# Decoder layer: windowed self-attention, cross-attention and a ternary-weight feed-forward

A Trainium2 kernel in raw Bass, and a series of changes to it. Each change is traced through the code, then its result is given.

The kernel takes sixteen sequences of 128 tokens, in eight groups of two, through three phases: `A` is windowed self-attention with rotary positions, `X` is cross-attention to a context, and `C` is a feed-forward layer with ternary weights. Each engine has its own program, and the programs are ordered only by semaphores, most of whose counts grow with the group index. The tensor engine forms products of high and low halves; the scalar engine makes the high halves, exponentials and GELU; the vector engine makes statistics, low halves, maxima and residuals. The pool engine makes `rstd`, rotates queries and keys, scales probabilities and splits weights. Buffers such as `stage`, `vareps`, `rstd`, `xn`, `craw` and `kB` are single and are used again by later groups, so each rewrite depends on a count that covers the last use.

## The inputs

The reference program's inputs, by name, type and shape:

~~~text
x: float32 [16, 128, 256]
ctx_1024: float32 [16, 128, 256]
L0_attn_Wqkv: float32 [256, 1536]
L0_attn_Wout: float32 [512, 256]
L0_xattn_w_q: float32 [1024, 256]
L0_xattn_w_k: float32 [1024, 256]
L0_xattn_w_v: float32 [1024, 256]
L0_xattn_w_o: float32 [256, 1024]
L0_ffn_W_fc: float32 [1024, 256]
L0_ffn_ln_w: float32 [1024]
L0_ffn_ln_b: float32 [1024]
L0_ffn_W_proj: float32 [256, 1024]
~~~

## The kernel

This version passes the check below. Parts that the changes do not touch are left out, as marked.

~~~python
from contextlib import ExitStack
from types import SimpleNamespace
import concourse.bass as bass
from concourse import mybir
F32 = mybir.dt.float32
F32R = mybir.dt.float32r
BF16 = mybir.dt.bfloat16
ALU = mybir.AluOpType
ACT = mybir.ActivationFunctionType
AX_X = mybir.AxisListType.X
P = 128
B, T, D = 16, 128, 256
NB = 2
G = B // NB
GT = NB * T
DC = D // P
HD = 64
H1 = 8
H2 = 16
I1 = H1 * HD
I2 = H2 * HD
F = 1024
FC = F // P
TH = 4
T1 = NB * H1 // TH
T2 = NB * H2 // TH
WP = 8
SCALE = HD ** -0.5
LN_EPS = 1e-5
GAMMA_EPS = 1e-6
def decoder_program(nc, x_d, ctxT_d, wqkv_d, wout_d, wx_d, wfcT_d, wprojT_d, lnw_d, lnb_d, const_d, out_d):
    with ExitStack() as ctx:
        nxt = [nc.sbuf_base + (-nc.sbuf_base) % 32]
        def region(nbytes):
            at = nxt[0]
            nxt[0] = at + nbytes
            return at
        def sb(name, shape, dt=F32, at=None):
            n = 2 if dt == BF16 else 4
            for s in shape[1:]:
                n *= s
            if at is None:
                at = region(n + (-n) % 32)
            return nc.alloc_sbuf_tensor_at(name, shape, dt, offset=at)
        def sem(name):
            return ctx.enter_context(nc.semaphore(name))
# ... lines 47 to 108 left out
        woraw = sb("woraw", [P, I1 // P, D], at=r_2 + 12288)
        w2 = sb("w2", [P, 2, WP, F], F32R, at=r_2)
        assert nxt[0] <= nc.sbuf_usable_end, nxt[0]
        def ps(name):
            return ctx.enter_context(nc.psum_tensor(name, [P, 512], F32))
# ... lines 114 to 119 left out
        ld_w2, ld_ctx, ld_f, st_out = (sem(n) for n in ("ld_w2", "ld_ctx", "ld_f", "st_out"))
        masks_ready, k_zeroed, kB_zeroed, ones_ready = (sem(n) for n in ("masks_ready", "k_zeroed", "kB_zeroed", "ones_ready"))
        w1h_ready, w1l_ready, wo_ready, woh_done = (sem(n) for n in ("w1h_ready", "w1l_ready", "wo_ready", "woh_done"))
        w2_hi, w2_ready = sem("w2_hi"), sem("w2_ready")
        abs_summed, gam_summed, thr_step, tern_neg, tern_ready = (
            sem(n) for n in ("abs_summed", "gam_summed", "thr_step", "tern_neg", "tern_ready"))
        def phase(tag, names):
            return SimpleNamespace(**{n: sem(f"{tag}_{n}") for n in names.split()})
        LN = "stats_done aggr_done vareps_done rstd_ready xn_ready lnt_done xh_ready xl_ready "
        PJ = "pj_ready "
        AT = ("s_ready maxed subbed exped summed rc_ready normed transposed pt_ready av_done oh_ready ol_ready "
              "out_ready resid_done ")
        A = phase("a", LN + PJ + AT + "roped k_step qk_ready")
        A.T, A.U, A.half = T1, 6, T1 // NB
        X = phase("b", LN + PJ + AT + "ch_done cl_ready v_ready q_ready ka_ready kd_ready")
        X.T, X.U, X.half = T2, 12, T2 // NB
        A.v_ready = sem("a_v_ready")
        C = phase("c", LN + PJ + "g_ready gstats_done gaggr_done gvareps_done grstd_ready gscaled gn_ready "
                  "gt_ready hh_ready hl_ready out_ready resid_done")
        C.U = 4
        def bcast(ap, n):
            return ap.unsqueeze(2).to_broadcast([P, ap.shape[1], n])
        def f32(ap):
            return ap.bitcast(F32)
        block = ctx.enter_context(nc.Block())
        @block.sync
        def _(sp):
            x_v = x_d.rearrange("(b t) d -> t b d", t=T)
            sp.dma_start(x_sb[:, 0:NB, :], x_v[:, 0:NB, :]).then_inc(ld_x0, 16)
            sp.dma_start(w1raw[:, :, :], wqkv_d.rearrange("(c p) n -> p c n", p=P)).then_inc(ld_w1, 16)
            sp.dma_start(const[:, :, :], const_d.rearrange("p (k n) -> p k n", k=5)).then_inc(ld_c, 16)
            sp.dma_start(woraw[:, :, :], wout_d.rearrange("(c p) n -> p c n", p=P)).then_inc(ld_wo, 16)
            sp.dma_start(x_sb[:, NB:B, :], x_v[:, NB:B, :]).then_inc(ld_xr, 16)
            sp.dma_start(lnw_bc[:, :], lnw_d.partition_broadcast(P)).then_inc(ld_ln, 16)
            sp.dma_start(lnb_bc[:, :], lnb_d.partition_broadcast(P)).then_inc(ld_ln, 16)
            def w2_load(i):
                sp.wait_ge(w2_ready, i)
                sp.dma_start(stage[:, :], wx_d[bass.ds(i, 1), :, :].rearrange("a p n -> p (a n)")).then_inc(ld_w2, 16)
            with sp.Fori(0, WP) as i:
                w2_load(i)
            ctx_v = ctxT_d.rearrange("(c p) n -> p c n", p=P)
            def ctx_load(n):
                sp.wait_ge(X.cl_ready, n)
                sp.dma_start(craw[:, :, :], ctx_v[:, :, bass.ds(n * GT, GT)]).then_inc(ld_ctx, 16)
            sp.wait_ge(A.qk_ready, 4 * G)
            ctx_load(0)
            sp.wait_ge(A.out_ready, NB * G)
            sp.dma_start(fraw[:, 0, :].rearrange("p (c n) -> p c n", c=DC),
                         wfcT_d.rearrange("(c p) n -> p c n", p=P)).then_inc(ld_f, 16)
            sp.dma_start(fraw[:, 1, :].rearrange("p (c n) -> p c n", c=FC),
                         wprojT_d.rearrange("(c p) n -> p c n", p=P)).then_inc(ld_f, 16)
            with sp.Fori(1, G) as n:
                ctx_load(n)
            out_v = out_d.rearrange("(b t) d -> t b d", t=T)
            with sp.Fori(0, G) as i:
                sp.wait_ge(C.resid_done, i + 1)
                sp.dma_start(out_v[:, bass.ds(NB * i, NB), :], x_sb[:, bass.ds(NB * i, NB), :]).then_inc(st_out, 16)
            sp.wait_ge(st_out, 16 * G)
        @block.tensor
        def _(pe):
            mm = nc.tensor.matmul
            def product(out, lh, ll, rh, rl, first, last):
                mm(out, lh, rh, start=first, stop=False)
                mm(out, lh, rl, start=False, stop=False)
                return mm(out, ll, rh, start=False, stop=last)
            def ln_transposes(ph, n):
                pe.wait_ge(ph.xn_ready, n + 1)
                for b in range(NB):
                    for c in range(DC):
                        last = nc.tensor.transpose(ps_x[:, c * GT + b * T:c * GT + (b + 1) * T],
                                                   xn[:, b, c * P:(c + 1) * P], ident)
                last.then_inc(ph.lnt_done, 1)
            def unit_bank(freed, n, u):
                done, per_group, count = freed[u]
                pe.wait_ge(done, n * per_group + count)
                return ps_p[u % 2]
            a_freed = [(A.roped, 4, 0), (A.v_ready, 2, 0), (A.roped, 4, 1), (A.roped, 4, 2), (A.roped, 4, 3),
                       (A.v_ready, 2, 1)]
            x_freed = [(X.v_ready, 4, 0), (X.v_ready, 4, 0), (X.v_ready, 4, 1), (X.v_ready, 4, 2),
# ... lines 199 to 201 left out
            def tr(ph, i, t):
                pe.wait_ge(ph.normed, i * ph.T + t + 1)
                pe.wait_ge(ph.pt_ready, i * ph.T + t)
                for h in range(TH):
                    last = nc.tensor.transpose(ps_t[:, h * P:(h + 1) * P],
                                               prob[:, t % 4, h * P:(h + 1) * P], ident)
                last.then_inc(ph.transposed, 1)
# ... lines 209 to 218 left out
            def project_out(ph, i, b, wh, wl, nj):
                pe.wait_ge(ph.ol_ready, i * ph.T + (b + 1) * ph.half)
                for j in range(nj):
                    last = product(ps_x[:, b * D:(b + 1) * D], oh[:, b, j, :], ol[:, b, j, :], wh(j), wl(j),
                                   j == 0, j == nj - 1)
                last.then_inc(ph.out_ready, 1)
            def a_lnt(n):
                if not isinstance(n, int) or n >= 2:
                    pe.wait_ge(A.resid_done, n - 1)
                ln_transposes(A, n)
            def a_qk(n, c, u):
                bank = unit_bank(a_freed, n, u)
                pe.wait_ge(A.xl_ready, n + 1)
                for ab in range(2):
                    col = (2 * c + ab) * P
                    for d in range(DC):
                        last = product(bank[:, ab * GT:(ab + 1) * GT], w1h[:, d, col:col + P], w1l[:, d, col:col + P],
                                       xh[:, d, :], xl[:, d, :], d == 0, d == DC - 1)
                last.then_inc(A.pj_ready, 1)
            def a_v(n, b, u):
                bank = unit_bank(a_freed, n, u)
                for d in range(DC):
                    last = product(bank[:, :], xh[:, d, b * T:(b + 1) * T], xl[:, d, b * T:(b + 1) * T],
                                   w1h[:, d, 2 * I1:], w1l[:, d, 2 * I1:], d == 0, d == DC - 1)
                last.then_inc(A.pj_ready, 1)
            def a_s(i, t):
                b, hg = t // A.half, t % A.half
                pe.wait_ge(A.subbed, i * T1 + max(t - 1, 0))
                pe.wait_ge(A.qk_ready, 4 * i + 4)
                mm(ps_s[t % 2][:, :], ident_b[:, :], mask_w[:, :, :], start=True, stop=False)
                for ab in range(2):
                    last = mm(ps_s[t % 2][:, :], qA[:, hg, ab, b * T:(b + 1) * T], kA[:, hg, ab, b, :, :],
                              start=False, stop=ab == 1)
                last.then_inc(A.s_ready, 1)
            def a_out(i, b):
                project_out(A, i, b, lambda j: woh[:, j, :], lambda j: wol[:, j, :], I1 // P)
# ... lines 255 to 298 left out
            def wx(k, piece, lo, hi):
                return w2[:, k, piece, lo:hi]
            def b_lnt(n):
                if isinstance(n, int) and n == 0:
                    pe.wait_ge(A.resid_done, G)
                else:
                    pe.wait_ge(X.resid_done, n - 1)
                ln_transposes(X, n)
            def b_pairs(n, c, u, base, src_h, src_l, ready):
# ... lines 308 to 316 left out
            def b_q(n, c, u):
                b_pairs(n, c, u, 0, xh, xl, X.xl_ready)
            def b_k(n, c, u):
                b_pairs(n, c, u, 2, ch, cl, X.cl_ready)
            def b_v(n, b, s, u):
                bank = unit_bank(x_freed, n, u)
                pe.wait_ge(X.cl_ready, n + 1)
                for d in range(DC):
                    last = product(bank[:, :], ch[:, d, b * T:(b + 1) * T], cl[:, d, b * T:(b + 1) * T],
                                   wx(0, 4 + d, s * 512, s * 512 + 512), wx(1, 4 + d, s * 512, s * 512 + 512),
                                   d == 0, d == DC - 1)
                last.then_inc(X.pj_ready, 1)
            def b_s(i, t):
                b, q = t // X.half, t % X.half
                pe.wait_ge(X.subbed, i * T2 + max(t - 1, 0))
                pe.wait_ge(X.q_ready, 4 * i + 4)
                pe.wait_ge(X.ka_ready, 2 * i + 2)
                pe.wait_ge(X.kd_ready, 2 * i + 2)
                mm(ps_s[t % 2][:, :], ident_b[:, :], mask_c[:, :, :], start=True, stop=False)
                for s in range(2):
                    pair = 2 * q + s
                    last = mm(ps_s[t % 2][:, s * 2 * P:(s + 1) * 2 * P], qB[:, pair, b * T:(b + 1) * T],
                              kB[:, pair, b, :, :], start=False, stop=s == 1)
                last.then_inc(X.s_ready, 1)
            def b_out(i, b):
                project_out(X, i, b, lambda j: wx(0, 6 + j // 4, j % 4 * D, j % 4 * D + D),
                            lambda j: wx(1, 6 + j // 4, j % 4 * D, j % 4 * D + D), I2 // P)
            pe.wait_ge(w2_ready, WP)
            b_lnt(0)
            b_v(0, 0, 0, 0)
# ... lines 347 to 353 left out
            def gamma_total():
                pe.wait_ge(abs_summed, 4)
                pe.wait_ge(ones_ready, 1)
                mm(ps_x[:, 0:4], ones_t[:, :], asum[:, :], start=True, stop=True).then_inc(gam_summed, 1)
            def b_step(i, n):
                b_s(i, 0)
                b_s(i, 1)
                if n is not None:
                    b_lnt(n)
                else:
                    pe.wait_ge(X.resid_done, G - 1)
                    gamma_total()
                b_s(i, 2)
                b_s(i, 3)
                pe.wait_ge(X.v_ready, 4 * i + 4)
                for t in range(4):
                    tr(X, i, t)
                    b_s(i, t + 4)
                    if t:
                        av(X, i, t - 1, vB)
                tr(X, i, 4)
                av(X, i, 3, vB)
                if n is not None:
                    b_v(n, 0, 0, 0)
                    b_v(n, 0, 1, 1)
                tr(X, i, 5)
                av(X, i, 4, vB)
                if n is not None:
                    b_q(n, 0, 2)
                    b_q(n, 1, 3)
                tr(X, i, 6)
                av(X, i, 5, vB)
                if n is not None:
                    b_q(n, 2, 4)
                    b_q(n, 3, 5)
                    pe.wait_ge(X.xl_ready, n + 1)
                else:
                    pe.wait_ge(thr_step, 1)
                b_out(i, 0)
                tr(X, i, 7)
                av(X, i, 6, vB)
                if n is not None:
                    b_k(n, 0, 6)
                    b_k(n, 1, 7)
                av(X, i, 7, vB)
                if n is not None:
                    b_k(n, 2, 8)
                    b_k(n, 3, 9)
                    b_v(n, 1, 0, 10)
                    b_v(n, 1, 1, 11)
                b_out(i, 1)
            with pe.Fori(0, G - 1) as i:
                b_step(i, i + 1)
            b_step(G - 1, None)
            def c_fc(n, b, s):
                u = 2 * b + s
                bank = unit_bank(c_freed, n, u)
                pe.wait_ge(C.xl_ready, n + 1)
                for d in range(DC):
                    w = wfc[:, d, s * 512:(s + 1) * 512]
                    mm(bank[:, :], xh[:, d, b * T:(b + 1) * T], w, start=d == 0, stop=False)
                    last = mm(bank[:, :], xl[:, d, b * T:(b + 1) * T], w, start=False, stop=d == DC - 1)
                last.then_inc(C.pj_ready, 1)
            def c_tr(i, b):
                pe.wait_ge(C.gn_ready, NB * i + b + 1)
                pe.wait_ge(C.hl_ready, 2 * (NB * i + b))
                for j in range(FC):
                    last = nc.tensor.transpose(ps_s[j // 4][:, j % 4 * P:(j % 4 + 1) * P],
                                               g[:, b, j * P:(j + 1) * P], ident)
                last.then_inc(C.gt_ready, 1)
            def c_out(i, b):
                pe.wait_ge(C.hl_ready, 2 * (NB * i + b + 1))
                pe.wait_ge(C.resid_done, i)
                for j in range(FC):
                    mm(ps_o[0][:, b * D:(b + 1) * D], hTh[:, b, j, :], wpj[:, j, :], start=j == 0, stop=False)
                    last = mm(ps_o[0][:, b * D:(b + 1) * D], hTl[:, b, j, :], wpj[:, j, :], start=False, stop=j == FC - 1)
                last.then_inc(C.out_ready, 1)
            def c_lnt(n):
                if isinstance(n, int) and n == 0:
                    pe.wait_ge(X.resid_done, G)
                else:
                    pe.wait_ge(C.xl_ready, n)
                ln_transposes(C, n)
            c_lnt(0)
            pe.wait_ge(tern_ready, 4)
            for b in range(NB):
                for s in range(2):
                    c_fc(0, b, s)
            def c_step(i, n):
# ... lines 443 to 453 left out
                c_out(i, 1)
            with pe.Fori(0, G - 1) as i:
                c_step(i, i + 1)
            c_step(G - 1, None)
        @block.scalar
        def _(act):
            def copy(out, in_):
                return nc.scalar.activation(out, in_, ACT.Copy)
            def x_hi(ph, n):
                act.wait_ge(ph.lnt_done, n + 1)
                act.wait_ge(ph.pj_ready, n * ph.U)
                copy(xh[:, :, :], ps_x[:, :].rearrange("p (c n) -> p c n", c=DC)).then_inc(ph.xh_ready, 1)
            def exp(ph, i, t):
                act.wait_ge(ph.subbed, i * ph.T + t + 1)
                nc.scalar.activation(prob[:, t % 4, :], prob[:, t % 4, :], ACT.Exp, scale=SCALE).then_inc(ph.exped, 1)
            def pt_copy(ph, i, t):
                act.wait_ge(ph.transposed, i * ph.T + t + 1)
                act.wait_ge(ph.av_done, i * ph.T + max(t - 1, 0))
                copy(probT[:, t % 2, :], ps_t[:, :]).then_inc(ph.pt_ready, 1)
            def o_hi(ph, i, t):
                b, q = t // ph.half, t % ph.half
                act.wait_ge(ph.av_done, i * ph.T + t + 1)
                act.wait_ge(ph.out_ready, NB * i)
                copy(oh[:, b, 2 * q:2 * q + 2, :],
                     ps_o[t % 2][:, 0:2 * P].rearrange("p (j n) -> p j n", j=2)
                     ).then_inc(ph.oh_ready, 1)
            def a_v(n, b, u):
                act.wait_ge(A.pj_ready, n * A.U + u + 1)
                if not (isinstance(n, int) and n == 0):
                    act.wait_ge(A.av_done, (n - 1) * T1 + (b + 1) * A.half)
                copy(vA[:, b, :], ps_p[u % 2][:, :]).then_inc(A.v_ready, 1)
# ... lines 485 to 489 left out
            def a_step(i, n):
# ... lines 491 to 506 left out
                if n is not None:
                    a_v(n, 1, 5)
            with act.Fori(0, G - 1) as i:
                a_step(i, i + 1)
            a_step(G - 1, None)
            def ctx_hi(n):
                act.wait_ge(ld_ctx, 16 * (n + 1))
                act.wait_ge(X.pj_ready, n * X.U)
                copy(ch[:, :, :], craw[:, :, :]).then_inc(X.ch_done, 1)
            def b_v(n, b, s, u):
                act.wait_ge(X.pj_ready, n * X.U + u + 1)
                if isinstance(n, int) and n == 0:
                    act.wait_ge(A.av_done, T1 * G)
                else:
                    act.wait_ge(X.av_done, (n - 1) * T2 + (b + 1) * X.half)
                copy(vB[:, b, s * 512:(s + 1) * 512], ps_p[u % 2][:, :]).then_inc(X.v_ready, 1)
            def b_q(n, c, u):
                act.wait_ge(X.pj_ready, n * X.U + u + 1)
                act.wait_ge(X.s_ready, n * T2)
                copy(qB[:, 2 * c:2 * c + 2, :], ps_p[u % 2][:, :].rearrange("p (j n) -> p j n", j=2)
                     ).then_inc(X.q_ready, 1)
            def b_k(n, c, u):
                act.wait_ge(X.pj_ready, n * X.U + u + 1)
                act.wait_ge(X.s_ready, n * T2)
                for h in range(2):
                    r = slice(HD * h, HD * h + HD)
                    last = copy(kB[r, 2 * c:2 * c + 2, :, h, :],
                                ps_p[u % 2][r, :].rearrange("p (j b n) -> p j b n", j=2, b=NB))
                last.then_inc(X.ka_ready, 1)
            ctx_hi(0)
            x_hi(X, 0)
            b_v(0, 0, 0, 0)
            b_v(0, 0, 1, 1)
            for c in range(4):
                b_q(0, c, 2 + c)
            act.wait_ge(kB_zeroed, 2)
            b_k(0, 0, 6)
            b_k(0, 1, 7)
            b_v(0, 1, 0, 10)
            b_v(0, 1, 1, 11)
            def abs_sums():
                act.wait_ge(ld_f, 32)
                for k in range(4):
                    if k:
                        act.wait_ge(abs_summed, k)
                    nc.scalar.activation(stage[:, :], fraw[:, k // 2, k % 2 * F:(k % 2 + 1) * F], ACT.Abs,
                                         accum_out=asum[:, k:k + 1]).then_inc(abs_summed, 1)
            def b_step(i, n):
                if n is None:
                    abs_sums()
                exp(X, i, 0)
                exp(X, i, 1)
                if n is not None:
                    x_hi(X, n)
                    ctx_hi(n)
                exp(X, i, 2)
                exp(X, i, 3)
                pt_copy(X, i, 0)
                for t in range(3):
                    exp(X, i, t + 4)
                    pt_copy(X, i, t + 1)
                    o_hi(X, i, t)
                exp(X, i, 7)
                pt_copy(X, i, 4)
                o_hi(X, i, 3)
                if n is not None:
                    b_v(n, 0, 0, 0)
                    b_v(n, 0, 1, 1)
                pt_copy(X, i, 5)
                o_hi(X, i, 4)
                if n is not None:
                    b_q(n, 0, 2)
                    b_q(n, 1, 3)
                pt_copy(X, i, 6)
                o_hi(X, i, 5)
                if n is not None:
                    b_q(n, 2, 4)
                    b_q(n, 3, 5)
                pt_copy(X, i, 7)
                o_hi(X, i, 6)
                if n is not None:
                    b_k(n, 0, 6)
                    b_k(n, 1, 7)
                o_hi(X, i, 7)
                if n is not None:
                    b_v(n, 1, 0, 10)
                    b_v(n, 1, 1, 11)
            with act.Fori(0, G - 1) as i:
                b_step(i, i + 1)
            b_step(G - 1, None)
            def c_gelu(n, b):
                for s in range(2):
                    u = 2 * b + s
                    act.wait_ge(C.pj_ready, n * C.U + u + 1)
                    if isinstance(n, int) and n == 0:
                        act.wait_ge(X.av_done, T2 * G)
                    else:
                        act.wait_ge(C.gt_ready, NB * (n - 1) + b + 1)
                    nc.scalar.activation(g[:, b, s * 512:(s + 1) * 512], ps_p[u % 2][:, :], ACT.Gelu
                                         ).then_inc(C.g_ready, 1)
            def c_hi(i, b):
                act.wait_ge(C.gt_ready, NB * i + b + 1)
                act.wait_ge(C.out_ready, max(i - 1, 0) * NB + b + 1 if isinstance(i, int) else (i - 1) * NB + b + 1
                            ) if not (isinstance(i, int) and i == 0) else act.wait_ge(X.s_ready, T2 * G)
                for s in range(2):
                    copy(hTh[:, b, 4 * s:4 * s + 4, :], ps_s[s][:, :].rearrange("p (j n) -> p j n", j=4)
                         ).then_inc(C.hh_ready, 1)
# ... lines 614 to 616 left out
            def c_step(i, n):
                if n is not None:
                    x_hi(C, n)
                c_hi(i, 0)
                if n is not None:
                    c_gelu(n, 0)
                c_hi(i, 1)
                if n is not None:
                    c_gelu(n, 1)
            c_step(0, 1)
            with act.Fori(1, G - 1) as i:
                c_step(i, i + 1)
            c_step(G - 1, None)
        @block.vector
        def _(dve):
            tt = nc.vector.tensor_tensor
            def x_stats(ph, n):
                for b in range(NB):
                    last = nc.vector.bn_stats(stats[:, b, :], x_sb[:, n * NB + b, :] if isinstance(n, int)
                                              else x_sb[:, bass.ds(n * NB + b, 1), :].rearrange("p a d -> p (a d)"))
                last.then_inc(ph.stats_done, 1)
                dve.wait_ge(ph.stats_done, n + 1)
                nc.vector.memset(scratch[:, :], 0.0)
                for b in range(NB):
                    last = nc.vector.bn_aggr(mv[:, b, :], stats[:, b, :])
                last.then_inc(ph.aggr_done, 1)
                dve.wait_ge(ph.aggr_done, n + 1)
                nc.vector.tensor_scalar(vareps[:, :], mv[:, :, 1], LN_EPS, None, ALU.add).then_inc(ph.vareps_done, 1)
            def x_norm(ph, n):
                dve.wait_ge(ph.rstd_ready, n + 1)
                dve.wait_ge(ph.lnt_done, n)
                for b in range(NB):
                    last = nc.vector.tensor_scalar(
                        xn[:, b, :], x_sb[:, n * NB + b, :] if isinstance(n, int)
                        else x_sb[:, bass.ds(n * NB + b, 1), :].rearrange("p a d -> p (a d)"),
                        mv[:, b, 0:1], rstd[:, b:b + 1], ALU.subtract, ALU.mult)
                last.then_inc(ph.xn_ready, 1)
            def x_lo(ph, n):
                dve.wait_ge(ph.xh_ready, n + 1)
                tt(xl[:, :, :], ps_x[:, :].rearrange("p (c n) -> p c n", c=DC), f32(xh[:, :, :]), ALU.subtract
                   ).then_inc(ph.xl_ready, 1)
            def max_sub(ph, i, t):
                dve.wait_ge(ph.s_ready, i * ph.T + t + 1)
                s = ps_s[t % 2][:, :].rearrange("p (h k) -> p h k", h=TH)
                nc.vector.reduce_max(mx[:, t % 4, :], s, AX_X).then_inc(ph.maxed, 1)
                dve.wait_ge(ph.maxed, i * ph.T + t + 1)
                if t >= 4:
                    dve.wait_ge(ph.transposed, i * ph.T + t - 3)
                elif not (isinstance(i, int) and i == 0):
                    dve.wait_ge(ph.transposed, (i - 1) * ph.T + ph.T - 3 + t)
                tt(prob[:, t % 4, :].rearrange("p (h k) -> p h k", h=TH), s, bcast(mx[:, t % 4, :], P), ALU.subtract
                   ).then_inc(ph.subbed, 1)
            def row_sum(ph, i, t):
                dve.wait_ge(ph.exped, i * ph.T + t + 1)
                nc.vector.reduce_sum(sm[:, t % 4, :], prob[:, t % 4, :].rearrange("p (h k) -> p h k", h=TH), AX_X
                                     ).then_inc(ph.summed, 1)
                dve.wait_ge(ph.summed, i * ph.T + t + 1)
                nc.vector.reciprocal(rc[:, t % 4, :], sm[:, t % 4, :]).then_inc(ph.rc_ready, 1)
            def o_lo(ph, i, t):
                b, q = t // ph.half, t % ph.half
                dve.wait_ge(ph.oh_ready, i * ph.T + t + 1)
                tt(ol[:, b, 2 * q:2 * q + 2, :],
                   ps_o[t % 2][:, 0:2 * P].rearrange("p (j n) -> p j n", j=2),
                   f32(oh[:, b, 2 * q:2 * q + 2, :]), ALU.subtract).then_inc(ph.ol_ready, 1)
            def resid(ph, i, bank):
                dve.wait_ge(ph.out_ready, NB * i + NB)
                xs = x_sb[:, bass.ds(NB * i, NB), :]
                tt(xs, bank[:, :].rearrange("p (b d) -> p b d", b=NB), xs, ALU.add).then_inc(ph.resid_done, 1)
            def a_rope(n, c, u):
                dve.wait_ge(A.pj_ready, n * A.U + u + 1)
                if c >= 2:
                    dve.wait_ge(A.qk_ready, n * 4 + c - 1)
                else:
                    dve.wait_ge(A.qk_ready, n * 4)
                bank = ps_p[u % 2][:, :].rearrange("p (a n) -> p a n", n=P)
                for dst, tab in ((ropec, cos_t), (ropes, sin_t)):
                    last = tt(dst[:, c % 2, :, :].rearrange("p a (b n) -> p (a b) n", n=P), bank,
                              tab.unsqueeze(1).to_broadcast([P, 4, P]), ALU.mult)
                last.then_inc(A.roped, 1)
            dve.wait_ge(ld_x0, 16)
            x_stats(A, 0)
# ... lines 698 to 737 left out
            a_step(0, 1)
            with dve.Fori(1, G - 1) as i:
                a_step(i, i + 1)
            a_step(G - 1, None)
            def b_k(n, c, u):
                dve.wait_ge(X.pj_ready, n * X.U + u + 1)
                dve.wait_ge(X.s_ready, n * T2)
                for h in range(2):
                    r = slice(HD * h, HD * h + HD)
                    last = nc.vector.tensor_copy(kB[r, 2 * c:2 * c + 2, :, h, :],
                                                 ps_p[u % 2][r, :].rearrange("p (j b n) -> p j b n", j=2, b=NB))
                last.then_inc(X.kd_ready, 1)
            dve.wait_ge(A.resid_done, G)
            x_stats(X, 0)
            x_norm(X, 0)
            dve.wait_ge(A.s_ready, T1 * G)
            nc.vector.memset(kB[0:HD, :, :, 1, :].rearrange("p j b n -> p (j b) n"), 0.0).then_inc(kB_zeroed, 1)
            x_lo(X, 0)
            dve.wait_ge(kB_zeroed, 2)
            b_k(0, 2, 8)
            b_k(0, 3, 9)
            def ternarise():
# ... lines 760 to 762 left out
                dve.wait_ge(thr_step, 1)
                nc.vector.tensor_scalar(thr[:, :], gam[:, :], 1.0 / (D * F), GAMMA_EPS, ALU.mult, ALU.add
                                        ).then_inc(thr_step, 1)
                dve.wait_ge(thr_step, 2)
                nc.vector.tensor_scalar(nthr[:, :], thr[:, :], -0.5, None, ALU.mult).then_inc(thr_step, 1)
                dve.wait_ge(thr_step, 3)
                nc.vector.tensor_scalar(thr[:, :], nthr[:, :], -1.0, None, ALU.mult).then_inc(thr_step, 1)
                dve.wait_ge(thr_step, 4)
                for k in range(4):
                    m = k // 2
                    raw = fraw[:, m, k % 2 * F:(k % 2 + 1) * F]
                    dst = wfc[:, k, :] if m == 0 else wpj[:, 4 * (k - 2):4 * (k - 1), :].rearrange("p j n -> p (j n)")
                    if k:
                        dve.wait_ge(tern_ready, k)
                    nc.vector.tensor_scalar(stage[:, :], raw, nthr[:, m:m + 1], None, ALU.is_lt).then_inc(tern_neg, 1)
                    dve.wait_ge(tern_neg, k + 1)
                    nc.vector.scalar_tensor_tensor(out=dst, in0=raw, scalar=thr[:, m:m + 1], in1=stage[:, :],
                                                   op0=ALU.is_gt, op1=ALU.subtract).then_inc(tern_ready, 1)
            def b_step(i, n):
                if n is not None:
                    x_stats(X, n)
                max_sub(X, i, 0)
                if n is not None:
                    x_norm(X, n)
                max_sub(X, i, 1)
                row_sum(X, i, 0)
                if n is not None:
                    x_lo(X, n)
                for t in range(1, 4):
                    max_sub(X, i, t + 1)
                    row_sum(X, i, t)
                for t in range(4, 7):
                    max_sub(X, i, t + 1)
                    o_lo(X, i, t - 4)
                    row_sum(X, i, t)
                o_lo(X, i, 3)
                row_sum(X, i, 7)
                if n is None:
                    ternarise()
                for t in range(4, 7):
                    o_lo(X, i, t)
                o_lo(X, i, 7)
                if n is not None:
                    b_k(n, 2, 8)
                    b_k(n, 3, 9)
                resid(X, i, ps_x)
            b_step(0, 1)
            with dve.Fori(1, G - 1) as i:
                b_step(i, i + 1)
            b_step(G - 1, None)
            def g_stats(n, b):
                dve.wait_ge(C.g_ready, 2 * (NB * n + b + 1))
# ... lines 815 to 823 left out
            def g_norm(n, b):
                nc.vector.scalar_tensor_tensor(out=g[:, b, :], in0=g[:, b, :], scalar=gmv[:, b, 0:1],
                                               in1=lnw_bc[:, :], op0=ALU.subtract, op1=ALU.mult).then_inc(C.gscaled, 1)
                dve.wait_ge(C.gscaled, NB * n + b + 1)
                dve.wait_ge(C.grstd_ready, NB * n + b + 1)
                nc.vector.scalar_tensor_tensor(out=g[:, b, :], in0=g[:, b, :], scalar=grstd[:, b:b + 1],
                                               in1=lnb_bc[:, :], op0=ALU.mult, op1=ALU.add).then_inc(C.gn_ready, 1)
            def h_lo(i, b):
                for s in range(2):
                    dve.wait_ge(C.hh_ready, 2 * (NB * i + b) + s + 1)
                    tt(hTl[:, b, 4 * s:4 * s + 4, :], ps_s[s][:, :].rearrange("p (j n) -> p j n", j=4),
                       f32(hTh[:, b, 4 * s:4 * s + 4, :]), ALU.subtract).then_inc(C.hl_ready, 1)
            dve.wait_ge(X.resid_done, G)
            dve.wait_ge(ld_ln, 32)
            x_stats(C, 0)
# ... lines 839 to 843 left out
            def c_step(i, n):
# ... lines 845 to 856 left out
                if n is not None:
                    g_norm(n, 1)
            with dve.Fori(0, G - 1) as i:
                c_step(i, i + 1)
            c_step(G - 1, None)
        @block.gpsimd
        def _(pool):
            tt = nc.gpsimd.tensor_tensor
            def x_rstd(ph, n):
                pool.wait_ge(ph.vareps_done, n + 1)
                tt(rstd[:, :], vareps[:, :], neghalf[:, :], ALU.pow).then_inc(ph.rstd_ready, 1)
            def p_norm(ph, i, t):
                pool.wait_ge(ph.rc_ready, i * ph.T + t + 1)
                p = prob[:, t % 4, :].rearrange("p (h k) -> p h k", h=TH)
                tt(p, p, bcast(rc[:, t % 4, :], P), ALU.mult).then_inc(ph.normed, 1)
            def a_rotate(n, c):
                pool.wait_ge(A.roped, 4 * n + c + 1)
                if not (isinstance(n, int) and n == 0):
                    pool.wait_ge(A.s_ready, n * T1)
                mc, ms = ropec[:, c % 2, :, :], ropes[:, c % 2, :, :]
                for ab, op in ((0, ALU.subtract), (1, ALU.add)):
                    if c < 2:
                        last = tt(qA[:, c, ab, :], mc[:, ab, :], ms[:, 1 - ab, :], op)
                    else:
                        for h in range(TH):
                            m = TH * ab + h
                            if m:
                                pool.wait_ge(A.k_step, 14 * n + 7 * (c - 2) + m)
                            else:
                                pool.wait_ge(A.qk_ready, 4 * n + c)
                            r = slice(32 * h, 32 * h + 32)
                            last = tt(kA[r, c - 2, ab, :, h, :],
                                      ropec[r, c % 2, ab, :].rearrange("p (b n) -> p b n", b=NB),
                                      ropes[r, c % 2, 1 - ab, :].rearrange("p (b n) -> p b n", b=NB), op)
                            if m < 2 * TH - 1:
                                last.then_inc(A.k_step, 1)
                last.then_inc(A.qk_ready, 1)
                if c == 3:
                    pool.wait_ge(A.qk_ready, 4 * n + 4)
            def w2_split(i):
                pool.wait_ge(ld_w2, 16 * (i + 1))
                hi, lo = (w2[:, k, bass.ds(i, 1), :].rearrange("p a n -> p (a n)") for k in range(2))
                nc.gpsimd.tensor_copy(hi, stage[:, :]).then_inc(w2_hi, 1)
                pool.wait_ge(w2_hi, i + 1)
                tt(lo, stage[:, :], f32(hi), ALU.subtract).then_inc(w2_ready, 1)
            nc.gpsimd.memset(neghalf[:, :], -0.5)
            nc.gpsimd.memset(kA[:, :, :, :, :, :], 0.0).then_inc(k_zeroed, 1)
            nc.gpsimd.memset(ones_t[:, :], 1.0).then_inc(ones_ready, 1)
            pool.wait_ge(ones_ready, 1)
            pool.wait_ge(k_zeroed, 1)
            x_rstd(A, 0)
            pool.wait_ge(ld_wo, 16)
            nc.gpsimd.tensor_copy(woh[:, :, :], woraw[:, :, :]).then_inc(woh_done, 1)
            pool.wait_ge(woh_done, 1)
            tt(wol[:, :, :], woraw[:, :, :], f32(woh[:, :, :]), ALU.subtract).then_inc(wo_ready, 1)
            for c in range(4):
                a_rotate(0, c)
            pool.wait_ge(w1l_ready, 1)
            pool.wait_ge(wo_ready, 1)
            def a_step(i, n):
                if n is not None:
                    x_rstd(A, n)
                p_norm(A, i, 0)
                p_norm(A, i, 1)
# ... lines 921 to 924 left out
                if n is not None:
                    a_rotate(n, 1)
                    a_rotate(n, 2)
                    a_rotate(n, 3)
                w2_split(i)
            with pool.Fori(0, G - 1) as i:
                a_step(i, i + 1)
            a_step(G - 1, None)
            def ctx_split(n):
                pool.wait_ge(X.pj_ready, n * X.U)
                pool.wait_ge(X.ch_done, n + 1)
                tt(cl[:, :, :], craw[:, :, :], f32(ch[:, :, :]), ALU.subtract).then_inc(X.cl_ready, 1)
            x_rstd(X, 0)
            pool.wait_ge(w2_ready, WP)
            pool.wait_ge(X.rstd_ready, 1)
            pool.wait_ge(A.s_ready, T1 * G)
            nc.gpsimd.memset(kB[HD:P, :, :, 0, :].rearrange("p j b n -> p (j b) n"), 0.0).then_inc(kB_zeroed, 1)
            pool.wait_ge(kB_zeroed, 2)
            ctx_split(0)
            def b_step(i, n):
                if n is not None:
                    x_rstd(X, n)
                for t in range(T2):
                    p_norm(X, i, t)
                    if n is not None and t == 1:
                        ctx_split(n)
            with pool.Fori(0, G - 1) as i:
                b_step(i, i + 1)
            b_step(G - 1, None)
            def g_rstd(n, b):
                pool.wait_ge(C.gvareps_done, NB * n + b + 1)
                tt(grstd[:, b:b + 1], gvareps[:, b:b + 1], neghalf[:, 0:1], ALU.pow).then_inc(C.grstd_ready, 1)
            x_rstd(C, 0)
            g_rstd(0, 0)
            g_rstd(0, 1)
            with pool.Fori(1, G) as n:
                x_rstd(C, n)
                g_rstd(n, 0)
                g_rstd(n, 1)
def _constants():
    import numpy as np
    inv = (1.0 / np.float32(10000.0) ** (np.arange(0, HD, 2, dtype=np.float32) / np.float32(HD))).astype(np.float32)
    ang = (np.arange(T, dtype=np.float32)[None, :] * inv[:, None]).astype(np.float32)
    cos, sin = np.tile(np.cos(ang), (TH, 1)), np.tile(np.sin(ang), (TH, 1))
    q, k = np.arange(T)[:, None], np.arange(T)[None, :]
    window = np.where((k <= q) & (k > q - 64), 0.0, -1e30)
    causal = np.where(k <= q, 0.0, -1e30)
    return np.concatenate([cos, sin, np.eye(P), window, causal], axis=1).astype(np.float32)
def kernel(x, ctx_1024, L0_attn_Wqkv, L0_attn_Wout, L0_xattn_w_q, L0_xattn_w_k, L0_xattn_w_v, L0_xattn_w_o,
           L0_ffn_W_fc, L0_ffn_ln_w, L0_ffn_ln_b, L0_ffn_W_proj):
    import numpy as np
    import concourse.bacc as bacc
    from concourse.bass_utils import run_bass_kernel_spmd
    wqkv = np.asarray(L0_attn_Wqkv)
    qk = wqkv[:, :2 * I1].reshape(D, 2, 2, TH, 2, 32).transpose(0, 1, 2, 4, 3, 5).reshape(D, 2 * I1)
    wqkv = np.concatenate([qk, wqkv[:, 2 * I1:]], axis=1)
    proj = [np.asarray(w).T.reshape(DC, P, I2) for w in (L0_xattn_w_q, L0_xattn_w_k, L0_xattn_w_v)]
# ... lines 982 to 996 left out
    aps = [nc.dram_tensor(k, v.shape, mybir.dt.from_np(v.dtype), kind="ExternalInput").ap() for k, v in arrays.items()]
    out = nc.dram_tensor("out", (B * T, D), F32, kind="ExternalOutput").ap()
# ... lines 999 to 1002 left out
~~~

## The check

Each version is built for the chip and then run in the instruction-level simulator with its race detector on. The run must end, and the outputs must be finite and agree with the reference within bounds. A version can fail by a data race (a PSUM bank conflict among them), a semaphore race, a deadlock, NaN or inf, wrong values, a read of memory that it has not written, or a refusal by the build. The simulator fills memory that was never written with NaN and refuses most reads of bytes that still belong to an earlier tile.

## Change 1, to the kernel above

~~~diff
--- before.py
+++ after.py
@@ -141,6 +141,9 @@
             return ap.unsqueeze(2).to_broadcast([P, ap.shape[1], n])
         def f32(ap):
             return ap.bitcast(F32)
+        def wait_if(engine, semaphore, value):
+            if not isinstance(value, int) or value > 0:
+                engine.wait_ge(semaphore, value)
         block = ctx.enter_context(nc.Block())
         @block.sync
         def _(sp):
@@ -153,13 +156,14 @@
             sp.dma_start(lnw_bc[:, :], lnw_d.partition_broadcast(P)).then_inc(ld_ln, 16)
             sp.dma_start(lnb_bc[:, :], lnb_d.partition_broadcast(P)).then_inc(ld_ln, 16)
             def w2_load(i):
-                sp.wait_ge(w2_ready, i)
+                wait_if(sp, w2_ready, i)
                 sp.dma_start(stage[:, :], wx_d[bass.ds(i, 1), :, :].rearrange("a p n -> p (a n)")).then_inc(ld_w2, 16)
-            with sp.Fori(0, WP) as i:
+            w2_load(0)
+            with sp.Fori(1, WP) as i:
                 w2_load(i)
             ctx_v = ctxT_d.rearrange("(c p) n -> p c n", p=P)
             def ctx_load(n):
-                sp.wait_ge(X.cl_ready, n)
+                wait_if(sp, X.cl_ready, n)
                 sp.dma_start(craw[:, :, :], ctx_v[:, :, bass.ds(n * GT, GT)]).then_inc(ld_ctx, 16)
             sp.wait_ge(A.qk_ready, 4 * G)
             ctx_load(0)
~~~

The change adds a `wait_if` helper that omits a wait whose value is the integer 0, uses it in `w2_load` and `ctx_load`, and issues `w2_load(0)` ahead of a loop that now starts at 1. Two things are to be checked: whether every later load overwrites `stage` only after `w2_ready` counts the preceding split, and whether `ctx_load(0)` writes `craw` only after every earlier use of those bytes.

`w2_load(i)` writes `stage`, and `w2_split(i)` reads it twice, for `hi` and for `lo`. The pool issues the `lo` subtraction only after `pool.wait_ge(w2_hi, i + 1)`, and that subtraction raises `w2_ready`. A count of i therefore covers both reads of pass i - 1. `w2_load(0)` passes the integer 0 and drops a wait that a counter starting at 0 meets at once. In `sp.Fori(1, WP)` the index is a loop value, not an `int`, so loads 1 to 7 each keep `w2_ready` at i.

`ctx_load(0)` also loses only a wait for 0. In front of it stands `sp.wait_ge(A.qk_ready, 4 * G)`, a count of 32: four increments in each of eight groups, the last from `a_rotate(7, 3)`. That line, which is untouched, orders the first write of `craw`. In `sp.Fori(1, G)` the wait remains: `X.cl_ready` at n says that `ctx_split(n - 1)` has read `craw`, and `ctx_split` had itself waited for `X.ch_done`, which closes the read in `ctx_hi`.

Verdict: it passes the check.

Result: the version passed the check.

## Change 2, to the kernel above

~~~diff
--- before.py
+++ after.py
@@ -772,8 +772,6 @@
                     m = k // 2
                     raw = fraw[:, m, k % 2 * F:(k % 2 + 1) * F]
                     dst = wfc[:, k, :] if m == 0 else wpj[:, 4 * (k - 2):4 * (k - 1), :].rearrange("p j n -> p (j n)")
-                    if k:
-                        dve.wait_ge(tern_ready, k)
                     nc.vector.tensor_scalar(stage[:, :], raw, nthr[:, m:m + 1], None, ALU.is_lt).then_inc(tern_neg, 1)
                     dve.wait_ge(tern_neg, k + 1)
                     nc.vector.scalar_tensor_tensor(out=dst, in0=raw, scalar=thr[:, m:m + 1], in1=stage[:, :],
@@ -934,13 +932,11 @@
                 pool.wait_ge(X.pj_ready, n * X.U)
                 pool.wait_ge(X.ch_done, n + 1)
                 tt(cl[:, :, :], craw[:, :, :], f32(ch[:, :, :]), ALU.subtract).then_inc(X.cl_ready, 1)
-            x_rstd(X, 0)
-            pool.wait_ge(w2_ready, WP)
-            pool.wait_ge(X.rstd_ready, 1)
             pool.wait_ge(A.s_ready, T1 * G)
             nc.gpsimd.memset(kB[HD:P, :, :, 0, :].rearrange("p j b n -> p (j b) n"), 0.0).then_inc(kB_zeroed, 1)
             pool.wait_ge(kB_zeroed, 2)
             ctx_split(0)
+            x_rstd(X, 0)
             def b_step(i, n):
                 if n is not None:
                     x_rstd(X, n)
~~~

The change drops the `tern_ready` wait inside `ternarise`, drops the pool waits on `w2_ready` and `X.rstd_ready`, and moves `x_rstd(X, 0)` behind `ctx_split(0)`. Two things are to be checked: whether `stage` is rewritten only after the preceding `scalar_tensor_tensor` has read it, and whether the pool's wait for `kB_zeroed` at 2 can be met before `x_rstd(X, 0)` has run.

In `ternarise` the `scalar_tensor_tensor` of pass k reads `stage`, and the `tensor_scalar` of the next pass rewrites it. No wait lies between; the last one in front is `tern_neg` at k + 1, which counts the preceding write only. That read is unguarded, but it lies in the last `b_step`.

`kB_zeroed` needs the pool's memset and the vector engine's. The latter follows `x_norm(X, 0)`, which waits for `X.rstd_ready` at 1, and `x_rstd(X, 0)` now stands behind `pool.wait_ge(kB_zeroed, 2)`. That circle cannot open.

The pool breaks earlier, at its memset of `kB[HD:P, ...]`. In front of it is the `lo` subtraction of `w2_split(7)` on 128 partitions. The remaining wait, `A.s_ready` at 32, counts `a_s` steps, none of which waits for `w2_ready`. The Trainium skill, "GPSIMD Engine Reference", says consecutive Pool instructions are no barrier between Q7 cores. Shares are dealt from an operand's first partition: 64 to 79 fall to core 4 in the subtraction and to core 0 in the memset. Both may write there at once.

Verdict: it fails with a data race.

Result: the version failed with a data race.

~~~text
RaceCondition: Serialization hazard (Pool instruction with Q7 core 4 writing SBUF partitions 64-79 then Pool instruction with Q7 core 0 writing SBUF partitions 64-79): the earlier instruction is Pool instruction #226 and engine Pool is only synchronized with Pool instructions through #225 when the current instruction issues; two Q7 cores both reading, or both writing, the same 16 SBUF partitions at the same time can corrupt data and hang the Pool engine (seen on trn2 hardware). Make the Pool engine wait for the earlier instruction's completion before it issues the current one.
Earlier instruction:
[cut]
~~~

## Change 3, on top of change 1

~~~diff
--- before.py
+++ after.py
@@ -406,7 +406,8 @@
                     b_v(n, 1, 0, 10)
                     b_v(n, 1, 1, 11)
                 b_out(i, 1)
-            with pe.Fori(0, G - 1) as i:
+            b_step(0, 1)
+            with pe.Fori(1, G - 1) as i:
                 b_step(i, i + 1)
             b_step(G - 1, None)
             def c_fc(n, b, s):
@@ -420,14 +421,14 @@
                 last.then_inc(C.pj_ready, 1)
             def c_tr(i, b):
                 pe.wait_ge(C.gn_ready, NB * i + b + 1)
-                pe.wait_ge(C.hl_ready, 2 * (NB * i + b))
+                wait_if(pe, C.hl_ready, 2 * (NB * i + b))
                 for j in range(FC):
                     last = nc.tensor.transpose(ps_s[j // 4][:, j % 4 * P:(j % 4 + 1) * P],
                                                g[:, b, j * P:(j + 1) * P], ident)
                 last.then_inc(C.gt_ready, 1)
             def c_out(i, b):
                 pe.wait_ge(C.hl_ready, 2 * (NB * i + b + 1))
-                pe.wait_ge(C.resid_done, i)
+                wait_if(pe, C.resid_done, i)
                 for j in range(FC):
                     mm(ps_o[0][:, b * D:(b + 1) * D], hTh[:, b, j, :], wpj[:, j, :], start=j == 0, stop=False)
                     last = mm(ps_o[0][:, b * D:(b + 1) * D], hTl[:, b, j, :], wpj[:, j, :], start=False, stop=j == FC - 1)
@@ -531,7 +532,7 @@
                      ).then_inc(X.q_ready, 1)
             def b_k(n, c, u):
                 act.wait_ge(X.pj_ready, n * X.U + u + 1)
-                act.wait_ge(X.s_ready, n * T2)
+                wait_if(act, X.s_ready, n * T2)
                 for h in range(2):
                     r = slice(HD * h, HD * h + HD)
                     last = copy(kB[r, 2 * c:2 * c + 2, :, h, :],
@@ -595,7 +596,8 @@
                 if n is not None:
                     b_v(n, 1, 0, 10)
                     b_v(n, 1, 1, 11)
-            with act.Fori(0, G - 1) as i:
+            b_step(0, 1)
+            with act.Fori(1, G - 1) as i:
                 b_step(i, i + 1)
             b_step(G - 1, None)
             def c_gelu(n, b):
@@ -648,7 +650,7 @@
                 nc.vector.tensor_scalar(vareps[:, :], mv[:, :, 1], LN_EPS, None, ALU.add).then_inc(ph.vareps_done, 1)
             def x_norm(ph, n):
                 dve.wait_ge(ph.rstd_ready, n + 1)
-                dve.wait_ge(ph.lnt_done, n)
+                wait_if(dve, ph.lnt_done, n)
                 for b in range(NB):
                     last = nc.vector.tensor_scalar(
                         xn[:, b, :], x_sb[:, n * NB + b, :] if isinstance(n, int)
~~~

The change peels `b_step(0, 1)` out of the tensor and scalar loops and applies `wait_if` in `c_tr`, `c_out`, the scalar `b_k` and `x_norm`. Two things are to be checked: whether the peeled step with integer arguments keeps every wait and increment of the loop's first pass, and whether `kB` and `xn` are safe to write at `n = 0` without the omitted waits.

In the peeled `b_step(0, 1)`, `n` is the integer 1, so the tests for `n == 0` fail and `b_lnt` and the scalar `b_v` take the loop's arm: `X.resid_done` at 0, `X.av_done` at 4 and 8. The scalar `b_k` waits for `X.s_ready` at 8, which is positive and kept. One peeled step, six trips and the final step make eight. `wait_if` in `c_tr` and `c_out` can drop only a wait for 0, which a counter starting at 0 already meets.

The scalar `b_k(0, 0, 6)` stands behind `act.wait_ge(kB_zeroed, 2)`, and both memsets of `kB` follow `A.s_ready` at 32. `x_norm(X, 0)` writes `xn` behind `dve.wait_ge(A.resid_done, G)`. The eighth residual needs `A.out_ready` at 16, hence group 7's scores, hence `A.qk_ready` at 32. Those projections waited in `a_qk` for `A.xl_ready` at 8, which rests on `A.lnt_done` at 8. All phase `A` transposes have therefore read `xn`. Phase `C` begins behind `X.resid_done` at 8, so group 7's `X` transposes have fed its output too.

Verdict: it passes the check.

Result: the version passed the check.

## Change 4, to the kernel above

~~~diff
--- before.py
+++ after.py
@@ -772,8 +772,6 @@
                     m = k // 2
                     raw = fraw[:, m, k % 2 * F:(k % 2 + 1) * F]
                     dst = wfc[:, k, :] if m == 0 else wpj[:, 4 * (k - 2):4 * (k - 1), :].rearrange("p j n -> p (j n)")
-                    if k:
-                        dve.wait_ge(tern_ready, k)
                     nc.vector.tensor_scalar(stage[:, :], raw, nthr[:, m:m + 1], None, ALU.is_lt).then_inc(tern_neg, 1)
                     dve.wait_ge(tern_neg, k + 1)
                     nc.vector.scalar_tensor_tensor(out=dst, in0=raw, scalar=thr[:, m:m + 1], in1=stage[:, :],
~~~

The change removes from `ternarise` the wait on `tern_ready` that preceded the `tensor_scalar` of each pass after the first. Two things are to be checked: whether `stage` is rewritten only after the preceding `scalar_tensor_tensor` has finished reading it, and whether `tern_ready` at 4 still means that all of `wfc` and `wpj` is written when the tensor engine passes its wait.

Pass k of `ternarise` has two vector instructions on `stage`. The `tensor_scalar` writes it and raises `tern_neg`; the `scalar_tensor_tensor` reads it as `in1` and raises `tern_ready`. The wait between them, `dve.wait_ge(tern_neg, k + 1)`, counts the write. After the read of pass 0 the next instruction is the `tensor_scalar` of pass 1, which writes all of `stage`, and no wait lies between.

The last wait in front of that rewrite is `tern_neg` at 1, so nothing covers the read. The Trainium skill, "VectorE: DVE Perf Modes", says that a held instruction starts only when every earlier Vector instruction has finished, and that one not held starts earlier. All operands here start at partition 0, in one quadrant, so this one is not held. The rewrite of `stage` is unordered against the read of pass 0.

`tern_ready` is raised once by each of four instructions, which write `wfc[:, 0, :]`, `wfc[:, 1, :]` and the two halves of `wpj`. `pe.wait_ge(tern_ready, 4)` needs all four, so that place holds; the race on `stage` remains.

Verdict: it fails with a data race.

Result: the version failed with a data race.

~~~text
RaceCondition: Single-core race (core 0)
WRITE(stage_73) without proper synchronization with prior op READ(stage_73) which is DVE instruction #742, but this WRITE is only synchronized with DVE instructions through #741.
Prior Instruction I-2734 : DVE TensorScalarPtr wait:S[tern_neg]>=1 out=[dt.float32r@wfc_101_set:[[2048, 128], [1, 1024]]] in=[dt.float32@fraw_100_set:[[4096, 128], [1, 1024]], dt.float32@thr_80_set:[[2, 128], [1, 1]], dt.float32@stage_73_set:[[1024, 128], [1, 1024]]] op0=AluOpType.is_gt reverse0=False op1=AluOpType.subtract reverse1=False apply_transpose=False is_tensor_scalar_addr=False is_scalar_tensor_tensor=True is_tensor_tensor_scan=False negate_second_output=False  update:S[tern_ready]++1
[cut]
~~~
